# A change to a kernel

A Trainium2 kernel in raw Bass. Each change is traced through the code before it is run; then its result is given, and at the end why.

## The inputs

From the reference program:

~~~python
kernel_name = 'mk_conv_seq_d4_conv_nchw512_r4_0f64cb'
~~~

The reference program's inputs, by name, type and shape:

~~~text
x: float32 [8, 128, 32, 32]
L0_conv_gn_w: float32 [128]
L0_conv_gn_b: float32 [128]
L0_conv_qkv_w: float32 [384, 128]
L0_conv_qkv_b: float32 [384]
L0_conv_proj_w: float32 [128, 128]
L0_conv_proj_b: float32 [128]
L1_conv_gamma: float32 [128]
L1_conv_beta: float32 [128]
L1_conv_w_qkv: float32 [384, 128]
L1_conv_b_qkv: float32 [384]
L1_conv_w_proj: float32 [128, 128]
L1_conv_b_proj: float32 [128]
L2_conv_gn_gamma: float32 [128]
L2_conv_gn_beta: float32 [128]
L2_conv_wq: float32 [128, 128]
L2_conv_bq: float32 [128]
L2_conv_wk: float32 [128, 128]
L2_conv_bk: float32 [128]
L2_conv_wv: float32 [128, 128]
L2_conv_bv: float32 [128]
L2_conv_wp: float32 [128, 128]
L2_conv_bp: float32 [128]
L3_conv_gamma: float32 [128]
L3_conv_beta: float32 [128]
L3_conv_wq: float32 [128, 128]
L3_conv_bq: float32 [128]
L3_conv_wk: float32 [128, 128]
L3_conv_bk: float32 [128]
L3_conv_wv: float32 [128, 128]
L3_conv_bv: float32 [128]
L3_conv_wo: float32 [128, 128]
L3_conv_bo: float32 [128]
~~~

## The kernel

This version passes the check below. Parts that the changes do not touch are left out, as marked.

~~~python
from contextlib import ExitStack
import concourse.bass as bass
from concourse import mybir
ALU = mybir.AluOpType
ACT = mybir.ActivationFunctionType
AX = mybir.AxisListType
F32 = mybir.dt.float32
BF16 = mybir.dt.bfloat16
F32R = mybir.dt.float32r
P = 128
T = 1024
B = 8
HALF = 512
TILES = T // P
GROUP = 4
HEADS = 8
CH = P // HEADS
QUAD = 4
TERMS = 6
KS = TERMS * CH
KM = KS + 3
W_Q, W_K, W_V, W_GAMMA, W_BETA, W_BQ, W_BK = 0, P, 2 * P, 3 * P, 3 * P + 1, 3 * P + 2, 3 * P + 3
NG = 3 * P + 4
W_P, W_BP, W_BV = NG, NG + P, NG + P + 1
NO = P + 1
NW = NG + NO + 1
def set_up_constants(nc, pool, gmat, ident, ready):
    nc.gpsimd.memset(gmat[:, :], 1.0 / GROUP).then_inc(ready, 1)
    pool.wait_ge(ready, 1)
    blocks = gmat[:, :].rearrange("p (g r) -> p g r", r=GROUP)
    nc.gpsimd.affine_select(out=blocks, in_=blocks, compare_op=ALU.is_ge, fill=0.0, base=0,
                            pattern=[[-GROUP, P // GROUP], [0, GROUP]], channel_multiplier=1).then_inc(ready, 1)
    pool.wait_ge(ready, 2)
    nc.gpsimd.affine_select(out=blocks, in_=blocks, compare_op=ALU.is_ge, fill=0.0, base=GROUP - 1,
                            pattern=[[GROUP, P // GROUP], [0, GROUP]], channel_multiplier=-1).then_inc(ready, 1)
    nc.gpsimd.memset(ident[:, :], 0.0).then_inc(ready, 1)
    pool.wait_ge(ready, 4)
    nc.gpsimd.affine_select(out=ident[:, :], in_=ident[:, :], compare_op=ALU.not_equal, fill=1.0, base=0,
                            pattern=[[-1, P]], channel_multiplier=1).then_inc(ready, 1)
def combine_weights(nc, to, wg):
    nc.tensor.matmul(to[:, P:2 * P], wg[:, W_V:W_V + P], wg[:, W_P:W_P + P], start=True, stop=True)
    nc.tensor.matmul(to[:, 2 * P:3 * P], wg[:, W_BV:W_BV + 1].to_broadcast([P, P]), wg[:, W_P:W_P + P], start=True, stop=True)
class Own:
    def __init__(self, eng, sem):
        self.eng, self.sem, self.n = eng, sem, 0
    def mark(self, instruction):
        instruction.then_inc(self.sem, 1)
        self.n += 1
    def wait(self):
        self.eng.wait_ge(self.sem, self.n)
    def done(self, instruction):
        self.mark(instruction)
        self.wait()
    def drain(self):
        self.eng.sem_inc(self.sem, -self.n)
        self.n = 0
def many_heads(nc, ctx0, kept, x, w, bv, out):
    EPS = 1e-5
    NEXT_EPS = 1e-6
    GROUPS = 2 * TILES
    UNITS = QUAD * TILES
    MH = UNITS // 2
    LEAD = 12
    AVG, K0, K1, MAX1, Q0, Q1, V0, V1, MAX0, O0, O1 = 0, 3, 4, 5, 6, 7, 8, 11, 13, 14, 15
    STATS = 8
    PAIRS = 2 * B // 2
    BANKS = 3
    STEP = 2 * UNITS
    CONSTS = 6
    def bank(pair, n):
        return (pair * 4 * STEP + n) % BANKS
    ctx = ExitStack()
    with ctx:
        def sb(name, shape, dt=F32):
            return ctx.enter_context(nc.sbuf_tensor("h_" + name, shape, dt))
        def psum(name, shape):
            return ctx.enter_context(nc.psum_tensor("h_" + name, shape, F32))
        def sem(name):
            return ctx0.enter_context(nc.semaphore("h_" + name))
        qrep = [sb(f"qrep{i}", [P, 2, HEADS, HALF], BF16) for i in range(2)]
        krep = [sb(f"krep{i}", [P, HEADS, T], BF16) for i in range(2)]
        vT = [sb(f"vT{i}", [P, TILES, HEADS, 32]) for i in range(2)]
        probs = [sb(f"probs{i}", [P, QUAD, HALF]) for i in range(2)]
        x_in = sb("x_in", [P, T])
        wg = sb("wg", [P, NW])
        bvb = sb("bvb", [P, P])
        h = sb("h", [P, T])
        parts = {"q": sb("qp", [P, 3, T], BF16), "k": sb("kp", [P, 3, T], BF16)}
        rest = sb("rest", [P, T])
        full, av, num, den, rden, rrep, attn, x_res, wo, gmat, ident, exponent, den_dram, rden_dram = (
            kept[name] for name in ("full", "av", "num", "den", "rden", "rrep", "attn", "x_res", "wo", "gmat", "ident",
                                    "exponent", "den_dram", "rden_dram"))
        y = sb("y", [P, T])
        half_nmax = sb("half_nmax", [P, 2, UNITS])
        nmax = sb("nmax", [P, UNITS])
        nrest = sb("nrest", [P, MH])
        nparts = [sb(f"nparts{i}", [P, 3, MH], BF16) for i in range(2)]
        mrow = [sb(f"mrow{i}", [3 * MH, P], BF16) for i in range(2)]
        bst = sb("bst", [P, 2, 6])
        mv = sb("mv", [P, 2])
        st2 = sb("st2", [P, 2])
        gs = sb("gs", [P, 2])
        co = sb("co", [P, 6])
        s_ps = [psum(f"s_ps{i}", [P, HALF]) for i in range(BANKS)]
        st_ps = [psum(f"st_ps{i}", [P, HALF]) for i in range(BANKS)]
        pv_ps = psum("pv", [P, HALF])
        misc = psum("misc", [P, HALF])
        consts = sem("consts")
        ones = sem("ones")
        kq_full = sem("kq_full")
        max_done = sem("max_done")
        scores_ready = sem("scores_ready")
        st_ready = sem("st_ready")
        exp_done = sem("exp_done")
        pv_done = sem("pv_done")
        pv_free = sem("pv_free")
        misc_act = sem("misc_act")
        misc_dve = sem("misc_dve")
        misc_for_act = sem("misc_for_act")
        misc_for_dve = sem("misc_for_dve")
        stats_ready = sem("stats_ready")
        coef_ready = sem("coef_ready")
        scale_ready = sem("scale_ready")
        h_ready = sem("h_ready")
        evacuated = sem("evacuated")
        parts_ready = sem("parts_ready")
        parts_free = sem("parts_free")
        rep_ready = sem("rep_ready")
        nmax_ready = sem("nmax_ready")
        nparts_ready = sem("nparts_ready")
        mrow_dma = sem("mrow_dma")
        av_ready = sem("av_ready")
        av_free = sem("av_free")
        o_in = sem("o_in")
        den_ready = sem("den_ready")
        rden_ready = sem("rden_ready")
        attn_ready = sem("attn_ready")
        y_ready = sem("y_ready")
        g_in = sem("g_in")
        rep_dma = [sem(f"rep_dma{i}") for i in range(2)]
        load_dma, av_dma, den_dma, store_dma = (
            sem(n) for n in ("load_dma", "av_dma", "den_dma", "store_dma"))
        act_own, dve_own, pool_own = sem("act_own"), sem("dve_own"), sem("pool_own")
        block = ctx.enter_context(nc.Block())
        def split_parts(engine, own, which):
            tt, whole, (lead, middle, last) = engine.tensor_tensor, full[which][:, :], (parts[which][:, p, :] for p in range(3))
            own.mark(tt(middle, whole, lead, ALU.subtract))
            own.done(tt(rest[:, :], whole, lead, ALU.subtract))
            own.done(tt(last, rest[:, :], middle, ALU.subtract))
        @block.sync
        def _(sp):
            def load_g(row, layer, columns=NG):
                sp.dma_start(x_in[:, :], row).then_inc(load_dma, 16)
                sp.dma_start(wg[:, 0:columns], w[layer, :, 0:columns]).then_inc(load_dma, 16)
                sp.dma_start(bvb[:, :], bv[layer, :, :].to_broadcast([P, P])).then_inc(load_dma, 16)
            def replicate(par, u, rows=None):
                landing = [0, 0]
                def await_turn(n):
                    if rows is not None and n >= 2:
                        sp.wait_ge(rep_dma[n % 2], landing[n % 2])
                def copy(n, to, source):
                    sp.dma_start(to, source).then_inc(rep_dma[n % 2], 16)
                    landing[n % 2] += 16
                sp.wait_ge(parts_ready, 2 * u + 1)
                for term, part in enumerate((0, 1, 2, 0, 1, 0)):
                    await_turn(term)
                    copy(term, krep[par][term * CH:(term + 1) * CH, :, :], parts["k"][:, part, :])
                sp.wait_ge(parts_ready, 2 * u + 2)
                for term, part in enumerate((0, 0, 0, 1, 1, 2)):
                    if term == 3 and rows is not None:
                        sp.wait_ge(mrow_dma, 16 * rows)
                    await_turn(TERMS + term)
# ... lines 173 to 192 left out
            def last_output(row):
                kept["gather"](sp, 1, av_dma)
                sp.dma_start(x_res[:, :], row).then_inc(load_dma, 16)
                sp.wait_ge(av_dma, 16 * 2 * (QUAD + 1))
                sp.sem_inc(av_dma, -16 * 2 * (QUAD + 1))
                sp.sem_inc(av_free, 1)
                sp.dma_start(den[:, :], den_dram.rearrange("h (p t) -> (h p) t", p=CH)).then_inc(den_dma, 16)
                sp.wait_ge(den_dma, 16)
                sp.sem_inc(den_dma, -16)
                sp.sem_inc(den_ready, 1)
            def spread():
                sp.dma_start(rden_dram.rearrange("h (p t) -> (h p) t", p=CH), rden[:, :]).then_inc(den_dma, 16)
                sp.wait_ge(den_dma, 16)
                sp.dma_start(rrep[:, :], rden_dram.rearrange("h (a t) -> h a t", a=1).to_broadcast([HEADS, CH, T])).then_inc(den_dma, 16)
                sp.wait_ge(load_dma, 16)
                sp.sem_inc(load_dma, -16)
                sp.wait_ge(den_dma, 32)
                sp.sem_inc(den_dma, -32)
                sp.sem_inc(o_in, 1)
            def image(n):
                return x[n, :, :] if n < B else out[n % B, :, :]
            def body(pair, first=False, last=False):
                for u in range(2):
                    i = 2 * pair + u
                    if first and u == 0:
                        sp.sem_inc(av_ready, 1)
                        sp.sem_inc(rden_ready, 1)
                    else:
                        sp.wait_ge(av_ready, 2 * u + 1)
                        last_output(image(i - 1))
                        sp.wait_ge(rden_ready, u + 1)
                        spread()
                    if not (last and u == 1):
                        replicate(1 - u, u, 4 * u + 3)
                    sp.wait_ge(y_ready, 2 * (u + 1))
                    if not (first and u == 0):
                        sp.dma_start(out[(i + B - 1) % B, :, :], y[:, :]).then_inc(store_dma, 16)
                        sp.wait_ge(store_dma, 16)
                        sp.sem_inc(store_dma, -16)
                    loads = 4
                    if last and u == 1:
                        loads = 1
                    else:
                        load_g(image(i + 2), (i + 2) // B, NW if last else NG)
                    sp.dma_start(wo[:, :], w[i // B, :, W_P:W_P + NO]).then_inc(load_dma, 16)
                    sp.wait_ge(load_dma, 16 * loads)
                    sp.sem_inc(load_dma, -16 * loads)
                    sp.sem_inc(g_in, 1)
                    sp.wait_ge(av_ready, 2 * u + 2)
                    kept["gather"](sp, 0, av_dma)
                if not last:
                    sp.sem_inc(parts_ready, -4)
                sp.sem_inc(av_ready, -4)
                sp.sem_inc(rden_ready, -2)
                sp.sem_inc(y_ready, -4)
            for pair in range(PAIRS):
                body(pair, pair == 0, pair == PAIRS - 1)
            sp.wait_ge(av_dma, 16 * (QUAD + 1))
        @block.gpsimd
        def _(pool):
            own = Own(pool, pool_own)
            set_up_constants(nc, pool, gmat, ident, consts)
            nc.gpsimd.memset(exponent[:, :], -0.5).then_inc(consts, 1)
            pool.wait_ge(consts, CONSTS)
            def coefficients(u):
                pool.wait_ge(coef_ready, u + 1)
                tt = nc.gpsimd.tensor_tensor
                own.done(tt(co[:, 4:5], co[:, 1:2], exponent[:, :], ALU.pow))
                own.done(tt(co[:, 2:3], co[:, 4:5], wg[:, W_GAMMA:W_GAMMA + 1], ALU.mult))
                own.done(tt(co[:, 5:6], gs[:, 0:1], co[:, 2:3], ALU.mult))
                own.done(tt(co[:, 3:4], wg[:, W_BETA:W_BETA + 1], co[:, 5:6], ALU.subtract))
                pool.sem_inc(scale_ready, 1)
            def split(n, which):
                pool.wait_ge(evacuated, n)
                split_parts(nc.gpsimd, own, which)
                pool.sem_inc(parts_ready, 1)
            def normalise(n):
                pool.wait_ge(o_in, n)
                nc.gpsimd.tensor_tensor(attn[:, :], num[:, :], rrep[:, :], ALU.mult).then_inc(attn_ready, 1)
            def split_max(n, th):
                pool.wait_ge(nmax_ready, n)
                new, to = nmax[:, th * MH:(th + 1) * MH], nparts[th]
                own.done(nc.gpsimd.tensor_scalar(to[:, 0, :], new, 1.0, None, ALU.mult))
                own.done(nc.gpsimd.tensor_tensor(nrest[:, :], new, to[:, 0, :], ALU.subtract))
                own.done(nc.gpsimd.tensor_scalar(to[:, 1, :], nrest[:, :], 1.0, None, ALU.mult))
                own.done(nc.gpsimd.tensor_tensor(to[:, 2, :], nrest[:, :], to[:, 1, :], ALU.subtract))
                pool.sem_inc(nparts_ready, 1)
            coefficients(0)
            for par in range(2):
                own.done(nc.gpsimd.memset(krep[par][KS:KM, :, :], 1.0))
                own.done(nc.gpsimd.memset(vT[par][:, :, :, CH:32], 1.0))
            pool.sem_inc(ones, 1)
            pool.sem_inc(coef_ready, -1)
            split_max(1, 0)
            pool.sem_inc(nmax_ready, -1)
            own.drain()
            def body(first=False, last=False):
                for u in range(2):
                    coefficients(u)
                    split_max(4 * u + 1, 1)
                    if not (last and u == 1):
                        split(2 * u + 1, "k")
                        split(2 * u + 2, "q")
                    if first and u == 0:
                        pool.sem_inc(o_in, 1)
                    else:
                        normalise(u + 1)
                    split_max(4 * u + 2, 0)
                    split_max(4 * u + 3, 1)
                    if not (last and u == 1):
                        split_max(4 * u + 4, 0)
                pool.sem_inc(coef_ready, -2)
                if not last:
                    pool.sem_inc(evacuated, -4)
                    pool.sem_inc(nmax_ready, -8)
                pool.sem_inc(o_in, -2)
                own.drain()
            for pair in range(PAIRS):
                body(pair == 0, pair == PAIRS - 1)
        @block.vector
        def _(dve):
            own = Own(dve, dve_own)
            def statistics(part):
                if part < 2:
                    own.mark(nc.vector.bn_stats(bst[:, part, :], x_in[:, part * HALF:(part + 1) * HALF]))
                elif part == 2:
                    own.wait()
                    own.mark(nc.vector.bn_aggr(mv[:, :], bst[:, :, :]))
                else:
                    own.wait()
                    own.mark(nc.vector.tensor_copy(st2[:, 0:1], mv[:, 0:1]))
                    nc.vector.scalar_tensor_tensor(out=st2[:, 1:2], in0=mv[:, 0:1], scalar=mv[:, 0:1], in1=mv[:, 1:2],
                                                   op0=ALU.mult, op1=ALU.add).then_inc(stats_ready, 1)
            def coefficients(n, eps=EPS, of_next=False):
                dve.wait_ge(misc_for_dve, n)
                own.done(nc.vector.tensor_copy(gs[:, :], misc[:, 0:2]))
                if of_next:
                    own.done(nc.vector.tensor_copy(kept["value_weights"][:, :], misc[:, P:3 * P]))
                dve.sem_inc(misc_dve, 1)
                own.done(nc.vector.scalar_tensor_tensor(out=co[:, 0:1], in0=gs[:, 0:1], scalar=gs[:, 0:1],
                                                        in1=gs[:, 1:2], op0=ALU.mult, op1=ALU.subtract))
                nc.vector.tensor_scalar(co[:, 1:2], co[:, 0:1], -1.0, eps, ALU.mult, ALU.add).then_inc(coef_ready, 1)
            def values(n, par, c, of_next=False):
                dve.wait_ge(misc_for_dve, n)
                if of_next:
                    nc.vector.tensor_tensor(
                        full["v"][:, c * HALF:(c + 1) * HALF].rearrange("p (s c) -> p s c", s=4),
                        misc[:, :].rearrange("p (s c) -> p s c", s=4),
                        kept["value_weights"][:, P:2 * P].rearrange("p (a c) -> p a c", a=1).to_broadcast([P, 4, P]),
                        ALU.add).then_inc(misc_dve, 1)
                    return
                nc.vector.tensor_tensor(
                    vT[par][:, 4 * c:4 * c + 4, :, 0:CH],
                    misc[:, :].rearrange("p (s h c) -> p s h c", s=4, h=HEADS),
                    bvb[:, :].rearrange("p (a h c) -> p a h c", a=1, h=HEADS).to_broadcast([P, 4, HEADS, CH]),
                    ALU.add).then_inc(misc_dve, 1)
            def invert(n):
                dve.wait_ge(den_ready, n)
                nc.vector.reciprocal(rden[:, :], den[:, :]).then_inc(rden_ready, 1)
            def output(n, c, nothing=False):
                dve.wait_ge(misc_for_dve, n)
                if not nothing:
                    own.done(nc.vector.scalar_tensor_tensor(
                        out=y[:, c * HALF:(c + 1) * HALF], in0=misc[:, :], scalar=wo[:, P:P + 1],
                        in1=x_res[:, c * HALF:(c + 1) * HALF], op0=ALU.add, op1=ALU.add))
                dve.sem_inc(misc_dve, 1)
                dve.sem_inc(y_ready, 1)
            def maximum(pair, n, unit, offset=0):
                for c in range(2):
# ... lines 362 to 366 left out
                    else:
                        own.done(reduce)
                        dve.sem_inc(max_done, 1)
                        half = slice(unit + 1 - MH, unit + 1)
                        nc.vector.tensor_tensor(nmax[:, half], half_nmax[:, 0, half], half_nmax[:, 1, half],
                                                ALU.min).then_inc(nmax_ready, 1)
# ... lines 373 to 382 left out
            own.done(nc.vector.tensor_tensor(
                vT[0][:, 4:8, :, 0:CH], misc[:, :].rearrange("p (s h c) -> p s h c", s=4, h=HEADS),
                bvb[:, :].rearrange("p (a h c) -> p a h c", a=1, h=HEADS).to_broadcast([P, 4, HEADS, CH]), ALU.add))
            dve.sem_inc(misc_dve, 1)
            dve.sem_inc(y_ready, 1)
# ... lines 388 to 398 left out
                for s in range(4):
                    u = s // 2
                    no_output = first and u == 0
                    for k in range(GROUPS):
                        if s % 2 == 0:
                            base = 5 * u
                            if k == AVG + 1:
                                coefficients(base + 1, *((NEXT_EPS, True) if last and u == 1 else ()))
                            if k == 5:
                                if no_output:
                                    dve.sem_inc(den_ready, 1)
                                else:
                                    invert(u + 1)
                            if k == V0 + 1:
                                values(base + 2, 1 - u, 0, last and u == 1)
                            if k == V1 + 1:
                                values(base + 3, 1 - u, 1, last and u == 1)
                            if k == O0 + 1:
                                output(base + 4, 0, no_output)
                        for unit in (2 * k, 2 * k + 1):
                            if s % 2 == 1 and unit % 2 == 1 and STATS <= k < STATS + 4 and not (last and s == 3):
                                if k == STATS:
                                    dve.wait_ge(g_in, u + 1)
                                statistics(k - STATS)
                            if not (last and s == 3 and unit + 2 * LEAD >= UNITS):
                                maximum(pair, UNITS * s + unit, (unit + 2 * LEAD) % UNITS)
                    if s % 2 == 0:
                        output(5 * u + 5, 1, no_output)
                if last:
                    dve.sem_inc(scores_ready, 4 * LEAD)
                if not last:
                    dve.sem_inc(g_in, -2)
                dve.sem_inc(misc_for_dve, -10)
                dve.sem_inc(den_ready, -2)
                dve.sem_inc(scores_ready, -4 * STEP)
                own.drain()
            for pair in range(PAIRS):
                body(pair, pair == 0, pair == PAIRS - 1)
        @block.scalar
        def _(act):
            own = Own(act, act_own)
            def evacuate(n, which, c, hold=False):
                act.wait_ge(misc_for_act, n)
                bias = wg[:, W_BQ:W_BQ + 1] if which == "q" else wg[:, W_BK:W_BK + 1]
                cols = slice(c * HALF, (c + 1) * HALF)
                own.mark(nc.scalar.activation(full[which][:, cols], misc[:, :], ACT.Identity, bias=bias))
            def leading(which, c):
                cols = slice(c * HALF, (c + 1) * HALF)
                own.mark(nc.scalar.copy(parts[which][:, 0, cols], full[which][:, cols]))
            def normalise(c):
                cols = slice(c * HALF, (c + 1) * HALF)
                nc.scalar.activation(h[:, cols], x_in[:, cols], ACT.Identity, bias=co[:, 3:4],
                                     scale=co[:, 2:3]).then_inc(h_ready, 1)
            def max_rows(n, th):
                act.wait_ge(misc_for_act, n)
                own.mark(nc.scalar.copy(mrow[th][:, :], misc[0:3 * MH, 0:P]))
            def send_max_rows(step, th):
                own.wait()
                act.sem_inc(misc_act, 1)
                par, quad = step // 2 % 2, step % 2
                act.dma_start(qrep[par][KS:KM, th, quad * QUAD:(quad + 1) * QUAD, :],
                              mrow[th][:, :]).then_inc(mrow_dma, 16)
            def sums(n, quad, th):
                act.wait_ge(pv_done, n + 2)
                own.mark(nc.scalar.copy(av[quad][:, th * HALF:(th + 1) * HALF], pv_ps[:, :]))
            act.wait_ge(scale_ready, 1)
            act.sem_inc(scale_ready, -1)
            normalise(0)
            normalise(1)
            for n, (which, c) in enumerate((("k", 0), ("k", 1), ("q", 0), ("q", 1))):
                evacuate(n + 1, which, c)
                own.wait()
                act.sem_inc(misc_act, 1)
                leading(which, c)
                own.wait()
                if c == 1:
                    act.sem_inc(kq_full, 1)
            max_rows(5, 0)
            send_max_rows(0, 0)
            act.sem_inc(misc_for_act, -5)
            own.drain()
            def body(pair, first=False, last=False):
                for s in range(4):
                    u, quad = s // 2, s % 2
                    base = 8 * u + 6 * quad
                    order = [MAX1, MAX0] if quad else [K0, K1, MAX1, Q0, Q1, MAX0]
                    if last and s == 3:
                        order = [MAX1]
                    for k in range(GROUPS):
                        g = GROUPS * s + k
                        act.wait_ge(pv_done, g + 1)
                        sums_due = k % TILES == 1 and not (first and g == 1)
                        if sums_due:
                            if k > TILES and quad == 0:
                                if first and u == 0:
                                    act.sem_inc(av_free, 1)
                                act.wait_ge(av_free, u + 1)
                            sums(g - 1, quad if k > TILES else 1 - quad, 0 if k > TILES else 1)
                        for j in range(QUAD):
                            n = QUAD * g + j
                            act.wait_ge(st_ready, n + 1)
                            nc.scalar.activation(probs[g % 2][:, j, :], st_ps[bank(pair, n)][:, :], ACT.Exp,
                                                 scale=1.0 / CH ** 0.5).then_inc(exp_done, 1)
                            if j == 0 and sums_due:
                                own.wait()
                                act.sem_inc(pv_free, 1)
                                if k < TILES:
                                    act.sem_inc(av_ready, 1)
                            if j == 0 and k - 1 in order:
                                if k - 1 == MAX1:
                                    send_max_rows(s, 1)
                                elif k - 1 == MAX0:
                                    send_max_rows(s + 1, 0)
                                else:
                                    own.wait()
                                    act.sem_inc(misc_act, 1)
                            if quad == 0 and not (last and u == 1):
                                if j == 1 and k - 1 in (K0, K1, Q0, Q1):
                                    leading("k" if k - 1 in (K0, K1) else "q", int(k - 1 in (K1, Q1)))
                                if j == 3 and k - 1 in (K1, Q1):
                                    own.wait()
                                    act.sem_inc(evacuated, 1)
                            if j % 2 == 1 and k == K0 - 1 and quad == 0:
                                if j == 1:
                                    act.wait_ge(scale_ready, u + 1)
                                normalise(j // 2)
                        if k in order:
                            n = base + order.index(k) + 1
                            if k in (MAX0, MAX1):
                                max_rows(n, 1 if k == MAX1 else 0)
                            else:
                                if k == K0:
                                    act.wait_ge(parts_free, u + 1)
                                evacuate(n, "k" if k in (K0, K1) else "q", int(k in (K1, Q1)))
                if not last:
                    act.sem_inc(misc_for_act, -16)
                act.sem_inc(pv_done, -4 * GROUPS)
                act.sem_inc(st_ready, -4 * GROUPS * QUAD)
                act.sem_inc(av_free, -2)
                act.sem_inc(scale_ready, -2)
                act.sem_inc(parts_free, -2)
                own.drain()
            for pair in range(PAIRS):
                body(pair, pair == 0, pair == PAIRS - 1)
            act.wait_ge(pv_done, 2)
            own.done(nc.scalar.copy(av[1][:, HALF:T], pv_ps[:, :]))
        @block.tensor
        def _(pe):
            def project(c, column, ready):
                in_columns(misc, wg[:, column:column + P], h[:, c * HALF:(c + 1) * HALF]).then_inc(ready, 1)
            def project_values(c, of_next=False):
                weights = kept["value_weights"][:, 0:P] if of_next else wg[:, W_V:W_V + P]
                for n in range(4):
                    t = 4 * c + n
                    product = in_columns(misc[:, n * P:(n + 1) * P], h[:, t * P:(t + 1) * P], weights)
                product.then_inc(misc_for_dve, 1)
            def project_output(c):
                in_columns(misc, wo[:, 0:P], attn[:, c * HALF:(c + 1) * HALF]).then_inc(misc_for_dve, 1)
            def average():
                in_columns(misc[:, 0:2], gmat[:, :], st2[:, :]).then_inc(misc_for_dve, 1)
            def transpose_max(th):
                rows = nparts[th][:, :, :].rearrange("p a b -> p (a b)")
                for first in range(0, 3 * MH, 32):
                    some = slice(first, min(first + 32, 3 * MH))
                    product = nc.tensor.matmul(misc[some, 0:P], rows[:, some], ident[:, :], start=True, stop=True)
                product.then_inc(misc_for_act, 1)
            def group_products(step, k):
                par, quad = step // 2, step % 2
                for j in range(QUAD):
                    product = nc.tensor.matmul(pv_ps[32 * j:32 * j + 32, :], vT[par][:, k % TILES, quad * QUAD + j, :],
                                               probs[k % 2][:, j, :], start=(k % TILES == 0),
                                               stop=(k % TILES == TILES - 1))
                return product
            def in_columns(to, stationary, moving):
                for j in range(P // 32):
                    columns = slice(32 * j, 32 * j + 32)
                    product = nc.tensor.matmul(to[columns, :], stationary[:, columns], moving, start=True, stop=True)
                return product
            def row_scores(pair, n, par, quad, unit, c):
                th, head, tile = unit // MH, quad * QUAD + unit % MH // (TILES // 2), unit % (TILES // 2)
                in_columns(s_ps[bank(pair, n)], qrep[par][0:KS, th, head, tile * P:(tile + 1) * P],
                           krep[par][0:KS, head, c * HALF:(c + 1) * HALF]).then_inc(scores_ready, 1)
            pe.sem_inc(pv_done, 2)
            pe.sem_inc(exp_done, QUAD)
            pe.sem_inc(pv_free, 1)
            pe.wait_ge(consts, 3)
            pe.wait_ge(stats_ready, 1)
            average()
            pe.wait_ge(misc_dve, 1)
            pe.wait_ge(h_ready, 2)
            project(0, W_K, misc_for_act)
            pe.wait_ge(misc_act, 1)
# ... lines 591 to 613 left out
            pe.sem_inc(misc_dve, -3)
            pe.sem_inc(h_ready, -2)
            pe.sem_inc(misc_act, -4)
            pe.sem_inc(rep_ready, -1)
# ... lines 618 to 620 left out
            def body(pair, first=False, last=False):
                for s in range(4):
                    u, quad = s // 2, s % 2
                    par = u
                    a, d = 8 * u, 5 * u
                    def products(k):
                        g = GROUPS * s + k
                        pe.wait_ge(exp_done, QUAD * (g + 2))
                        if k % TILES == 0:
                            pe.wait_ge(pv_free, 2 * s + k // TILES + 1)
                        group_products((s if k >= 0 else s - 1) % 4, k % GROUPS).then_inc(pv_done, 1)
                    def in_shared_bank(k):
                        if k == MAX1:
                            if quad == 0:
                                pe.wait_ge(misc_act, a + 3)
                            else:
# ... lines 637 to 641 left out
                        elif k == MAX0:
                            if quad == 0:
                                pe.wait_ge(misc_dve, d + 3)
                            else:
                                pe.wait_ge(misc_act, a + 8)
                            pe.wait_ge(nparts_ready, 2 * s + 2)
                            transpose_max(0)
                        elif quad == 1:
                            pass
                        elif k == AVG:
# ... lines 652 to 655 left out
                            average()
                        elif k == K0:
                            pe.wait_ge(misc_dve, d + 1)
                            pe.wait_ge(h_ready, 2 * (u + 1))
                            project(0, W_K, misc_for_act)
                        elif k == K1:
# ... lines 662 to 689 left out
                    def m_unit(unit, half):
                        of_next, m = divmod(unit + 2 * LEAD, UNITS)
                        ms = s + of_next
                        if last and ms == 4:
                            return
                        n = STEP * s + 2 * unit + half
                        pe.wait_ge(max_done, n - BANKS + 1 + 4)
                        if m == 0 and half == 0 and ms % 2 == 0:
                            pe.wait_ge(rep_ready, u + 1)
                        row_scores(pair, n, ms // 2 % 2, ms % 2, m, half)
                    for k in range(GROUPS):
# ... lines 701 to 703 left out
                        for j in range(QUAD):
                            n = QUAD * (GROUPS * s + k) + j
                            head = quad * QUAD + j
                            pe.wait_ge(exp_done, n - BANKS + 1 + QUAD)
                            in_columns(st_ps[bank(pair, n)], krep[par][0:KM, head, st * P:(st + 1) * P],
# ... lines 709 to 723 left out
                pe.sem_inc(misc_dve, -10)
                pe.sem_inc(h_ready, -4)
                pe.sem_inc(nparts_ready, -8)
                pe.sem_inc(attn_ready, -2)
# ... lines 728 to 731 left out
def one_head(nc, ctx0, kept, w, bv, out):
    EPS = 1e-6
    SCALE = float(P) ** -0.5
    HT = TILES // 2
    PAIRS = 2 * B // 2
    BODY = 2 * TILES
    STATS = 3
    PLACES = {"avg": (0, 1), "k0": (2, 2), "k1": (3, 2), "q0": (4, 2), "v0": (5, 1),
              "q1": (6, 2), "v1": (7, 1)}
    FIRST_PLACES = dict(PLACES, o0=(3, 0), o1=(4, 1))
    FOR_ACT = ("k0", "k1", "q0", "q1")
    HI, LO = 0, 1
    def shared_bank(first, last):
        places, number, before = [], {}, {}
# ... lines 746 to 758 left out
    with ctx:
        def sb(name, shape, dt=F32):
            return ctx.enter_context(nc.sbuf_tensor("o_" + name, shape, dt))
        def psum(name, shape):
            return ctx.enter_context(nc.psum_tensor("o_" + name, shape, F32))
        def sem(name):
            return ctx0.enter_context(nc.semaphore("o_" + name))
# ... lines 766 to 770 left out
        pT = [sb(f"pT{i}", [P, 2, TILES, HALF], F32R) for i in range(2)]
        x_in = sb("x_in", [P, T])
        wg = [sb(f"wg{i}", [P, NW]) for i in range(2)]
        value_weights = kept["value_weights"]
# ... lines 775 to 782 left out
        gs = sb("gs", [P, 2])
        co = sb("co", [P, 6])
        gmat, exponent = kept["gmat"], kept["exponent"]
        nmax = sb("nmax", [P, 2])
        bias = sb("bias", [P, 2])
        rsum = sb("rsum", [P, 2])
        rinv = sb("rinv", [P, 2])
# ... lines 790 to 833 left out
        def _(sp):
            def load_weights(par, layer):
                sp.dma_start(wg[par][:, :], w[layer, :, :]).then_inc(w_dma[par], 16)
            sp.dma_start(x_in[:, :], out[1, :, :]).then_inc(x_dma, 16)
            kept["gather"](sp, 1, rows_dma)
            load_weights(1, 2)
# ... lines 840 to 851 left out
            def body(pair, last=False):
                for u in range(2):
                    i = 2 * pair + u
                    if not last:
                        sp.wait_ge(w_used, u + 1)
                        load_weights(u, ((i + 2) // B + 2) % 4)
                        sp.wait_ge(x_used, u + 1)
                        sp.dma_start(x_in[:, :], out[(i + 2) % B, :, :]).then_inc(x_dma, 16)
                    sp.wait_ge(y_ready, 2 * (u + 1))
                    sp.dma_start(out[(i + B - 1) % B, :, :], y[:, :]).then_inc(o_dma, 16)
# ... lines 862 to 870 left out
            for c in range(2):
                sp.wait_ge(y_ready, c + 1)
                cols = slice(c * HALF, (c + 1) * HALF)
                sp.dma_start(out[B - 1, :, cols], y[:, cols]).then_inc(store_dma, 16)
            sp.wait_ge(store_dma, 32)
        @block.gpsimd
        def _(pool):
            own = Own(pool, pool_own)
            nc.gpsimd.tensor_scalar(ident[:, :], kept["ident"][:, :], 1.0, None, ALU.mult).then_inc(consts, 1)
            def coefficients(n, par):
                pool.wait_ge(coef_ready, n)
                tt = nc.gpsimd.tensor_tensor
                own.done(tt(co[:, 4:5], co[:, 1:2], exponent[:, :], ALU.pow))
                own.done(tt(co[:, 2:3], co[:, 4:5], wg[par][:, W_GAMMA:W_GAMMA + 1], ALU.mult))
                own.done(tt(co[:, 5:6], gs[:, 0:1], co[:, 2:3], ALU.mult))
                own.done(tt(co[:, 3:4], wg[par][:, W_BETA:W_BETA + 1], co[:, 5:6], ALU.subtract))
            def split(source, hi, lo, ready):
                own.done(nc.gpsimd.tensor_copy(hi, source))
                nc.gpsimd.tensor_tensor(lo, source, hi.bitcast(F32), ALU.subtract).then_inc(ready, 1)
            def split_kq(n, operand, name, c):
                pool.wait_ge(kq_full, n)
                cols = slice(c * HALF, (c + 1) * HALF)
                split(full[name][:, cols], operand[:, HI, cols], operand[:, LO, cols], kq_parts)
            def split_v(par, c):
                tiles = slice(c * HT, (c + 1) * HT)
                split(full["v"][:, c * HALF:(c + 1) * HALF].rearrange("p (s c) -> p s c", s=HT),
                      vT[par][:, HI, tiles, :], vT[par][:, LO, tiles, :], v_parts)
            def split_weights(par):
                pool.wait_ge(w_dma[par], 16)
                pool.sem_inc(w_dma[par], -16)
                pool.sem_inc(w_ready, 1)
                weights = wg[par][:, 0:2 * P]
                own.done(nc.gpsimd.tensor_copy(w_parts[:, HI, :], weights))
                own.done(nc.gpsimd.tensor_tensor(w_parts[:, LO, :], weights, w_parts[:, HI, :].bitcast(F32), ALU.subtract))
            def normalise_and_split():
                for c in range(2):
                    cols = slice(c * HALF, (c + 1) * HALF)
                    own.done(nc.gpsimd.tensor_scalar(h[:, cols], x_in[:, cols], co[:, 2:3], co[:, 3:4], ALU.mult, ALU.add))
                    if c == 1:
                        pool.sem_inc(x_used, 1)
                    split(h[:, cols], h_parts[:, HI, cols], h_parts[:, LO, cols], h_parts_ready)
            def stage_g(u, par, finish=False):
                split_weights(par)
                coefficients(u + 1, par)
                normalise_and_split()
                if finish:
                    pool.wait_ge(rrep_ready, 1)
                    own.done(nc.gpsimd.tensor_tensor(attn[:, :], kept["num"][:, :], kept["rrep"][:, :], ALU.mult))
                    pool.sem_inc(attn_ready, 1)
                split_kq(4 * u + 1, k[par], "k", 0)
# ... lines 921 to 930 left out
            def body(first=False, last=False):
                for u in range(2 - last):
                    stage_g(u, 1 - u, finish=first and u == 0)
                if not last:
                    pool.sem_inc(coef_ready, -2)
                    pool.sem_inc(kq_full, -8)
                    pool.sem_inc(v_full, -4)
                own.drain()
# ... lines 939 to 943 left out
        def _(dve):
            own = Own(dve, dve_own)
            def statistics(part):
                if part < 2:
                    own.mark(nc.vector.bn_stats(bst[:, part, :], x_in[:, part * HALF:(part + 1) * HALF]))
                    return
                own.wait()
                if part == 2:
                    own.mark(nc.vector.bn_aggr(mv[:, :], bst[:, :, :]))
                else:
                    own.done(nc.vector.tensor_copy(st2[:, 0:1], mv[:, 0:1]))
                    nc.vector.scalar_tensor_tensor(out=st2[:, 1:2], in0=mv[:, 0:1], scalar=mv[:, 0:1], in1=mv[:, 1:2],
                                                   op0=ALU.mult, op1=ALU.add).then_inc(stats_ready, 1)
            def coefficients(n, new_layer):
                dve.wait_ge(misc_for_dve, n)
                own.done(nc.vector.tensor_copy(gs[:, :], misc[:, 0:2]))
                if not new_layer:
                    dve.sem_inc(misc_dve, 1)
                own.done(nc.vector.scalar_tensor_tensor(out=co[:, 0:1], in0=gs[:, 0:1], scalar=gs[:, 0:1],
                                                        in1=gs[:, 1:2], op0=ALU.mult, op1=ALU.subtract))
                nc.vector.tensor_scalar(co[:, 1:2], co[:, 0:1], -1.0, EPS, ALU.mult, ALU.add).then_inc(coef_ready, 1)
                if new_layer:
                    own.done(nc.vector.tensor_copy(value_weights[:, :], misc[:, P:3 * P]))
                    dve.sem_inc(misc_dve, 1)
            def values(n, c):
                dve.wait_ge(misc_for_dve, n)
                own.done(nc.vector.tensor_tensor(
                    full["v"][:, c * HALF:(c + 1) * HALF].rearrange("p (s c) -> p s c", s=HT),
                    misc[:, :].rearrange("p (s c) -> p s c", s=HT),
                    value_weights[:, P:2 * P].rearrange("p (a c) -> p a c", a=1).to_broadcast([P, HT, P]), ALU.add))
                dve.sem_inc(misc_dve, 1)
                dve.sem_inc(v_full, 1)
                if c == 1:
                    dve.sem_inc(w_used, 1)
            def output(source, c):
                own.done(nc.vector.scalar_tensor_tensor(
                    out=y[:, c * HALF:(c + 1) * HALF], in0=source, scalar=wo[:, P:P + 1],
                    in1=x_res[:, c * HALF:(c + 1) * HALF], op0=ALU.add, op1=ALU.add))
                dve.sem_inc(y_ready, 1)
            def layer_1_output(n, c):
                dve.wait_ge(misc_for_dve, n)
                output(misc[:, :], c)
                dve.sem_inc(misc_dve, 1)
            def finish(n, c):
                dve.wait_ge(half_ready, n)
                output(attn[:, c * HALF:(c + 1) * HALF], c)
            def maximum(n, tile):
                dve.wait_ge(s_ready, n)
                b = tile % 2
                own.done(nc.vector.tensor_reduce(nmax[:, b:b + 1], s_ps[b][:, :, :], AX.XY, ALU.max, negate=True))
                nc.vector.tensor_scalar(bias[:, b:b + 1], nmax[:, b:b + 1], SCALE, None, ALU.mult).then_inc(bias_ready, 1)
            def invert(n, tile):
                dve.wait_ge(exp_ready, n)
                b = tile % 2
                nc.vector.reciprocal(rinv[:, b:b + 1], rsum[:, b:b + 1]).then_inc(rinv_ready, 1)
            def rests(m):
                for bank in range(2):
                    dve.wait_ge(hi_ready, 2 * m + bank + 1)
                    to = (slice(None), slice(bank * HT, (bank + 1) * HT), slice(m % HT * P, (m % HT + 1) * P))
                    pt = pT[m // HT % 2]
                    nc.vector.tensor_tensor(pt[:, LO, :, :][to], t_ps[bank][:, :, :],
                                            pt[:, HI, :, :][to].bitcast(F32), ALU.subtract).then_inc(t_free, 1)
            def split_rest(n, operand, name):
                dve.wait_ge(hi_of_first, n)
                nc.vector.tensor_tensor(operand[:, LO, :], full[name][:, :], operand[:, HI, :].bitcast(F32),
                                        ALU.subtract).then_inc(kq_parts, 2)
# ... lines 1010 to 1075 left out
        def _(act):
            own = Own(act, act_own)
            def evacuate(n, name, c, par):
                act.wait_ge(misc_for_act, n)
                column = W_BK if name == "k" else W_BQ
                own.done(nc.scalar.activation(full[name][:, c * HALF:(c + 1) * HALF], misc[:, :], ACT.Identity,
                                              bias=wg[par][:, column:column + 1]))
                act.sem_inc(misc_act, 1)
                act.sem_inc(kq_full, 1)
            def exponentials(n, tile):
                act.wait_ge(bias_ready, n)
                b = tile % 2
                nc.scalar.activation(probs[b][:, :], s_ps[b][:, :, :], ACT.Exp, bias=bias[:, b:b + 1], scale=SCALE,
                                     accum_out=rsum[:, b:b + 1]).then_inc(exp_ready, 1)
            def divide(n, tile):
                act.wait_ge(rinv_ready, n)
                b = tile % 2
                nc.scalar.activation(probs[b][:, :], probs[b][:, :], ACT.Copy, scale=rinv[:, b:b + 1]).then_inc(p_ready, 1)
            def products(n, c):
                act.wait_ge(pv_ready, n)
                own.done(nc.scalar.copy(attn[:, c * HALF:(c + 1) * HALF], pv_ps[:, :]))
                act.sem_inc(pv_free, 1)
                act.sem_inc(half_ready, 1)
# ... lines 1099 to 1137 left out
        def _(pe):
            def project(c, column):
                cols = slice(c * HALF, (c + 1) * HALF)
                split_product(misc[:, :], lambda part: w_parts[:, part, column:column + P],
                              lambda part: h_parts[:, part, cols]).then_inc(misc_for_act, 1)
            def project_values(c):
                for n in range(4):
                    t = 4 * c + n
                    last = nc.tensor.matmul(misc[:, n * P:(n + 1) * P], h[:, t * P:(t + 1) * P],
                                            value_weights[:, 0:P], start=True, stop=True)
                last.then_inc(misc_for_dve, 1)
            def project_output(c):
                nc.tensor.matmul(misc[:, :], wo[:, 0:P], attn[:, c * HALF:(c + 1) * HALF],
                                 start=True, stop=True).then_inc(misc_for_dve, 1)
            def average():
                nc.tensor.matmul(misc[:, 0:2], gmat[:, :], st2[:, :], start=True, stop=True).then_inc(misc_for_dve, 1)
            def split_product(to, stationary, moving, start=True, stop=True):
                pairs = ((HI, HI), (HI, LO), (LO, HI))
                for n, (a, b) in enumerate(pairs):
                    last = nc.tensor.matmul(to, stationary(a), moving(b), start=start and n == 0,
                                            stop=stop and n == len(pairs) - 1)
                return last
            def scores(par, n):
                tile = n % TILES
                for c in range(2):
                    last = split_product(s_ps[n % 2][:, c, :],
                                         lambda part: q[par][:, part, tile * P:(tile + 1) * P],
                                         lambda part: k[par][:, part, c * HALF:(c + 1) * HALF])
                last.then_inc(s_ready, 1)
            def products(half, quarter):
                for st in (2 * quarter, 2 * quarter + 1):
                    last = split_product(pv_ps[:, :], lambda part: vT[half // 2 % 2][:, part, st, :],
                                         lambda part: pT[half % 2][:, part, st, :],
                                         start=(st == 0), stop=(st == TILES - 1))
                if quarter == 3:
                    last.then_inc(pv_ready, 1)
# ... lines 1174 to 1254 left out
    def column(a):
        return np.asarray(a).reshape(P, 1)
# ... lines 1257 to 1281 left out
def keep(nc, ctx):
    def sb(name, shape, dt=F32):
        return ctx.enter_context(nc.sbuf_tensor(name, shape, dt))
    kept = {
# ... lines 1286 to 1298 left out
        "den_dram": nc.dram_tensor("den_dram", (HEADS, T), F32).ap(),
        "rden_dram": nc.dram_tensor("rden_dram", (HEADS, T), F32).ap(),
    }
    def gather(sp, quad, done):
        rows = kept["av"][quad]
        sp.dma_start(kept["den_dram"][quad * QUAD:(quad + 1) * QUAD, :], rows[CH:P:32, :]).then_inc(done, 16)
        for j in range(QUAD):
            to = (quad * QUAD + j) * CH
            sp.dma_start(kept["num"][to:to + CH, :], rows[32 * j:32 * j + CH, :]).then_inc(done, 16)
    kept["gather"] = gather
    return kept
def program(nc, x, w, bv, out):
    with ExitStack() as ctx:
        kept = keep(nc, ctx)
        many_heads(nc, ctx, kept, x, w, bv, out)
        one_head(nc, ctx, kept, w, bv, out)
def kernel(**inputs):
# ... lines 1316 to 1322 left out
    args = [nc.dram_tensor(name, a.shape, F32, kind="ExternalInput").ap() for name, a in arrays.items()]
    out = nc.dram_tensor("out_dram", (B, P, T), F32, kind="ExternalOutput").ap()
# ... lines 1325 to 1328 left out
~~~

## The check

Each version is built for the chip and then run in the instruction-level simulator with its race detector on. The run must end, and the outputs must be finite and agree with the reference within bounds. A version can fail by a data race, a semaphore race, a deadlock, NaN or inf, wrong values, a read of memory that it has not written, or a refusal by the build. The simulator fills memory that was never written with NaN and refuses most reads of bytes that still belong to an earlier tile. The race detector takes semaphore waits and drains, with what follows from them, as order. Queue order serves between TensorE's matmuls and transposes, except in the row-tile case below; on another engine it does not order a compute instruction's write after an earlier compute instruction's read, whatever the distance. It also counts as data races, when nothing orders them, two engines on one PSUM bank and 32-partition quadrant, reads included; two matmuls from different row tiles of one tiling mode into one bank and quadrant; and two Pool instructions in which different Q7 cores both read or both write the same 16 partitions, the cores being counted from each operand's start partition. A wait on an engine's compute instruction covers its earlier compute instructions. Most reads of SBUF or PSUM bytes last written under another tensor's name are refused, padding included.

## Change 1, to the kernel above

~~~diff
--- before.py
+++ after.py
@@ -120,7 +120,6 @@
         misc_for_dve = sem("misc_for_dve")
         stats_ready = sem("stats_ready")
         coef_ready = sem("coef_ready")
-        scale_ready = sem("scale_ready")
         h_ready = sem("h_ready")
         evacuated = sem("evacuated")
         parts_ready = sem("parts_ready")
@@ -261,7 +260,10 @@
                 own.done(tt(co[:, 2:3], co[:, 4:5], wg[:, W_GAMMA:W_GAMMA + 1], ALU.mult))
                 own.done(tt(co[:, 5:6], gs[:, 0:1], co[:, 2:3], ALU.mult))
                 own.done(tt(co[:, 3:4], wg[:, W_BETA:W_BETA + 1], co[:, 5:6], ALU.subtract))
-                pool.sem_inc(scale_ready, 1)
+                for c in range(2):
+                    cols = slice(c * HALF, (c + 1) * HALF)
+                    nc.gpsimd.tensor_scalar(h[:, cols], x_in[:, cols], co[:, 2:3], co[:, 3:4],
+                                            ALU.mult, ALU.add).then_inc(h_ready, 1)
             def split(n, which):
                 pool.wait_ge(evacuated, n)
                 split_parts(nc.gpsimd, own, which)
@@ -445,10 +447,6 @@
             def leading(which, c):
                 cols = slice(c * HALF, (c + 1) * HALF)
                 own.mark(nc.scalar.copy(parts[which][:, 0, cols], full[which][:, cols]))
-            def normalise(c):
-                cols = slice(c * HALF, (c + 1) * HALF)
-                nc.scalar.activation(h[:, cols], x_in[:, cols], ACT.Identity, bias=co[:, 3:4],
-                                     scale=co[:, 2:3]).then_inc(h_ready, 1)
             def max_rows(n, th):
                 act.wait_ge(misc_for_act, n)
                 own.mark(nc.scalar.copy(mrow[th][:, :], misc[0:3 * MH, 0:P]))
@@ -461,10 +459,6 @@
             def sums(n, quad, th):
                 act.wait_ge(pv_done, n + 2)
                 own.mark(nc.scalar.copy(av[quad][:, th * HALF:(th + 1) * HALF], pv_ps[:, :]))
-            act.wait_ge(scale_ready, 1)
-            act.sem_inc(scale_ready, -1)
-            normalise(0)
-            normalise(1)
             for n, (which, c) in enumerate((("k", 0), ("k", 1), ("q", 0), ("q", 1))):
                 evacuate(n + 1, which, c)
                 own.wait()
@@ -518,10 +512,6 @@
                                 if j == 3 and k - 1 in (K1, Q1):
                                     own.wait()
                                     act.sem_inc(evacuated, 1)
-                            if j % 2 == 1 and k == K0 - 1 and quad == 0:
-                                if j == 1:
-                                    act.wait_ge(scale_ready, u + 1)
-                                normalise(j // 2)
                         if k in order:
                             n = base + order.index(k) + 1
                             if k in (MAX0, MAX1):
@@ -535,7 +525,6 @@
                 act.sem_inc(pv_done, -4 * GROUPS)
                 act.sem_inc(st_ready, -4 * GROUPS * QUAD)
                 act.sem_inc(av_free, -2)
-                act.sem_inc(scale_ready, -2)
                 act.sem_inc(parts_free, -2)
                 own.drain()
             for pair in range(PAIRS):
~~~

### Trace

1. The hunks, in order.
- Hunk 1 removes the semaphore `scale_ready`.
- Hunk 2 replaces `pool.sem_inc(scale_ready, 1)` in Pool's `coefficients` with two `nc.gpsimd.tensor_scalar` ops. They read `x_in[:, cols]`, `co[:, 2:3]` and `co[:, 3:4]`, write `h[:, cols]`, and each increments `h_ready` by 1.
- Hunk 3 removes ScalarE's `normalise`.
- Hunk 4 removes ScalarE's prologue wait and decrement on `scale_ready`, and both `normalise` calls.
- Hunk 5 removes the wait and both `normalise` calls at `k == K0 - 1` in ScalarE's body.
- Hunk 6 removes `act.sem_inc(scale_ready, -2)`.

2. Legality. `h`, `x_in` and `co` are fp32 SBUF tensors, so Pool touches no PSUM. All operands start at partition 0 over 128 partitions, so core k serves partitions 16k to 16k+15 in every op. The result `x*co2 + co3` equals the old Identity activation with scale and bias, up to rounding. No buffer is added.

3. Neighbours on Pool. `co[:, 2:3]` and `co[:, 3:4]` are written under `own.done`, which waits for completion before the new ops issue. The two new ops write disjoint halves of `h`. The following Pool ops (memsets of `krep` and `vT`, `split_max`) touch other tensors, and each is under `own.done`. The next `coefficients` therefore rewrites `co[:, 2:4]` only after a wait that covers the `h` ops.

4. Count on `h_ready`. The prologue gives two increments, against `pe.wait_ge(h_ready, 2)` and `-2`. Each body gives four, against waits at 2 and 4 and, in all but the last, `-4`. The counts match. Can the body's first increment come before PE's prologue `-2`? It needs `coef_ready`, which needs PE's body `average()`, issued after that decrement. For u=1 and later bodies the same chain runs through PE's `average`, so each increment follows the earlier wait or decrement.

5. Reads of `x_in` by Pool. DVE runs `dve.wait_ge(g_in, u + 1)`, then `statistics`, then `stats_ready`, PE `average`, DVE `coefficients`, `coef_ready` and Pool. The load has landed before Pool reads. The prologue statistics are in left-out lines 373 to 398.

6. Overwrite of `x_in`. In the body, `load_g` follows `sp.wait_ge(y_ready, 2 * (u + 1))`. DVE's `output(5*u+5, 1)` gives that increment after PE's projections at O1 = 15, or after left-out increments in the first trip. SP also runs `replicate`, which waits on `parts_ready` (2u+2), incremented by Pool after `own.done` ops that follow the `h` writes. In the last trip, u=1, no `load_g` happens. The reload after the prologue is in left-out lines 173 to 192. The printed `dve.sem_inc(y_ready, 1)` follows a V projection, which PE issues after `h_ready` reaches 2, so this path is unchanged.

7. Overwrite of `h` while PE still reads it. PE reads `h` at K0 to V1 (groups 3 to 11) of steps s=0 and s=2. The next write needs `coef_ready`, which follows `dve.wait_ge(misc_for_dve, base+1)`, met by the next `average()`. That matmul comes later in TensorE's queue, and a wait on it covers the earlier ones. This hazard is closed by the `average` increment.

8. Overwrite of `co` by DVE. DVE writes only `co[:, 0:2]` and `gs`. Pool's reads of those are untouched by the diff. ScalarE no longer reads `co`.

9. The waits removed from ScalarE. The wait on `scale_ready` also ordered ScalarE after all earlier Pool work: `split`, `normalise`, `split_max`. Which ScalarE accesses relied on that?
- `evacuate` writes `full`, read by Pool's `split_parts`, and `leading` writes `parts[.., 0]`. Both follow `act.wait_ge(misc_for_act, n)` at K0, met by PE's `project`, which follows `pe.wait_ge(h_ready, 2*(u+1))`. That is now a Pool increment issued after all that Pool work, so the order survives through PE.
- Between k=2 and the K0 evacuation ScalarE only runs `Exp` into `probs`, under its own waits.
- In the prologue `evacuate(1, "k", 0)` reads `wg` and `misc` after `misc_for_act`, behind the same chain.

10. What the old `h_ready` gave PE and Pool about ScalarE. Before the change, PE's wait on `h_ready` at K0 covered every ScalarE instruction and sequencer op up to k=2 of s=0 or s=2. That includes the end-of-body decrements `misc_for_act -16`, `pv_done -64`, `st_ready -256`, `av_free -2` and `parts_free -2`.
- Does PE increment `misc_for_act` at K0 of the next body without order against the `-16`? At k=3 PE has already issued `pe.wait_ge(exp_done, n - BANKS + 1 + QUAD)` for new-body n up to about 11, met only by new-body `Exp` ops that follow the decrements. With the offset of QUAD = 4, n=3 needs 5, the first new-body exp. By group 3 this order exists.
- In the prologue, `act.sem_inc(misc_for_act, -5)` likewise precedes the body's first exp.

11. Use of the `misc` bank. At K0 PE waits `misc_dve >= d+1`, after DVE's copy of the average. ScalarE's last read of `misc` was `max_rows` at MAX0 of the previous step, released through `misc_act`. The AVG wait is in left-out lines 652 to 655, and it precedes k=2, so it never rested on `h_ready`.

12. Deadlock? Pool order per u is `coefficients(u)` and then `split_max(4u+1, 1)`. Before `coefficients(1)` Pool must pass `split_max(4, 0)`, as before, when `scale_ready` came from the same place. The new ops have no waits of their own. PE at K0 now depends on Pool directly rather than through ScalarE, so an edge is removed and no cycle is added.

13. `coef_ready` in the prologue. `pool.sem_inc(coef_ready, -1)` stays after the `own.done` memsets. DVE's next increment needs the body `average`, whose order against that decrement runs through `nparts_ready` and left-out lines, none of which the diff touches. `split_max(1, 0)` follows the decrement and feeds the prologue transpose, which PE issues before the body.

14. Handover to `one_head`. The last `h` is projected inside `many_heads` with `of_next`. `scale_ready` had a net count of zero and is not used elsewhere in the printed lines. In the last trip, u=1, Pool's final `h` ops are covered by the next `split_max` with `own.done`.

15. Weighing. No fault is certain on the printed lines. The riskiest new access is Pool's write of `h` against TensorE's earlier reads, closed by `pool.wait_ge(coef_ready, u + 1)` behind the later `average()`. Next is the lost ScalarE-to-PE order, closed by the `exp_done` waits. The remaining risk is a race through the left-out prologue lines. The version is expected to pass.

Verdict before the run: it passes the check (chance of passing: 85 in 100).

### Result

The version failed with a data race.

~~~text
RaceCondition: Serialization hazard (Pool instruction with Q7 core 6 writing SBUF partitions 96-111 then Pool instruction with Q7 core 0 writing SBUF partitions 96-111): the earlier instruction is Pool instruction #17 and engine Pool is only synchronized with Pool instructions through #15 when the current instruction issues; two Q7 cores both reading, or both writing, the same 16 SBUF partitions at the same time can corrupt data and hang the Pool engine (seen on trn2 hardware). Make the Pool engine wait for the earlier instruction's completion before it issues the current one.
Earlier instruction:
I-1317 :  PL TensorScalarPtr out=[dt.float32@h_h_set+512:[[1024, 128], [1, 512]]] in=[dt.float32@h_x_in_set+512:[[1024, 128], [1, 512]], dt.float32@h_co_set+2:[[6, 128], [1, 1]], dt.float32@h_co_set+3:[[6, 128], [1, 1]]] op0=AluOpType.mult reverse0=False op1=AluOpType.add reverse1=False apply_transpose=False is_tensor_scalar_addr=False is_scalar_tensor_tensor=False is_tensor_tensor_scan=False negate_second_output=False  update:S[h_h_ready]++1
Current instruction:
I-1318 :  PL Memset out=[dt.bfloat16@h_krep0_set+786432:[[8192, 3], [1, 8192]]] mode=Const constant=16256  update:S[h_pool_own]++1
~~~

## Trying a fix

Earlier instruction #17 is the second new `tensor_scalar`: it writes `h[:, 512:1024]` over 128 partitions, so core 6 writes partitions 96-111. The current instruction is the first `memset` of `krep[0][KS:KM, :, :]`. KS = 6 * 16 = 96 and KM = 99, and cores count from the operand's start partition, so core 0 writes there. Pool is synchronized only through #15, just before the two new ops: the change's `.then_inc(h_ready, 1)` signals PE, but Pool itself never waits. Different tensors do not remove this hazard. The wait inside the `memset`'s `own.done` comes after its issue. A repair that keeps this order of the ops must make Pool wait for both `h` writes, or drain, before the `memset`. Putting `own.done` in `coefficients` serves every call; the other printed Pool op off partition 0 is the second `krep` `memset`, already preceded by a wait.

~~~diff
--- before.py
+++ after.py
@@ -263,6 +263,7 @@
                 for c in range(2):
                     cols = slice(c * HALF, (c + 1) * HALF)
-                    nc.gpsimd.tensor_scalar(h[:, cols], x_in[:, cols], co[:, 2:3], co[:, 3:4],
-                                            ALU.mult, ALU.add).then_inc(h_ready, 1)
+                    own.done(nc.gpsimd.tensor_scalar(h[:, cols], x_in[:, cols], co[:, 2:3], co[:, 3:4],
+                                                     ALU.mult, ALU.add))
+                    pool.sem_inc(h_ready, 1)
             def split(n, which):
                 pool.wait_ge(evacuated, n)
~~~

Each `h` write now completes under `own.done` before the next Pool instruction, so core 6 has finished when the `memset` issues. `h_ready` still rises twice per `coefficients`, now after completion, so PE's waits and decrements keep their counts. `own.n` grows by two per call and `drain` subtracts it. Pool waits only on its own work, so no cycle appears. The remaining risk is an order once supplied by ScalarE that rests on left-out lines and was hidden by this early failure. Chance of passing: 86 in 100.

The patched version passed the check.

The run confirms that waiting on both `h` writes removes the reported hazard and that no second fault shows; the patched version was not run on a chip. The patch cures the fault and keeps the change. It gives up Pool's overlap of the two halves, which one wait after the second would keep. The forecast's "now after completion" is no difference: the old `.then_inc(h_ready, 1)` also fired on completion.

## Why change 1 failed

The deciding rule comes from the check: Q7 cores are counted from each operand's start partition, and two cores may not both read, or both write, the same 16 partitions in two Pool instructions without a wait or an explicit drain between them, whatever the tensor. Before the change, the `own.done` on the `co[:, 3:4]` write stood in front of the memset.

The message reports corruption and hangs on trn2. The Trainium skill's "GPSIMD Engine Reference" agrees that consecutive Pool instructions are no barrier between cores.

The trace in hindsight. Step 3 named the right neighbour and dismissed it: "The following Pool ops (memsets of `krep` and `vT`, `split_max`) touch other tensors, and each is under `own.done`." It left two things unchecked.
- It took different tensors to mean no hazard, where the check's rule on Q7 cores speaks of partitions.
- It took `own.done` to guard the op it wraps. The printed `done` is `mark` and then `wait`, so it holds back only later ops.

Step 2 checked start partitions for the new operands alone; the slice `krep[par][KS:KM, :, :]` was printed and was not evaluated.

Step 15's "No fault is certain on the printed lines" is therefore false: the printed lines leave this pair in the prologue without a wait. The counts in steps 4 and 10 hold.

To carry over. When a change adds a Pool op whose completion Pool itself does not wait for, evaluate the start partition of each operand of that op and of the Pool ops that no Pool wait separates from it, on any tensor, reads against reads and writes against writes, since Q7 cores are counted from that start. A helper that marks and then waits orders the ops after it, not the op it wraps.
